# A change to a kernel

A Trainium2 kernel in raw Bass. Each change is traced through the code before it is run; then its result is given, and at the end why.

## The inputs

From the reference program:

~~~python
kernel_name = 'mk_vit_tower_cls_d1_tok_img512_r4_086c2f'
~~~

The reference program's inputs, by name, type and shape:

~~~text
x: float32 [64, 2, 104, 104]
cls_tok: float32 [1, 1, 128]
L0_tok_gamma: float32 [10, 104, 104]
L0_tok_beta: float32 [10, 104, 104]
L0_tok_W: float32 [128, 10, 8, 8]
L0_tok_b: float32 [128]
L0_attn_Wq: float32 [128, 128]
L0_attn_Wk: float32 [128, 128]
L0_attn_Wv: float32 [128, 128]
L0_attn_memory0: float32 [128, 128]
L0_ffn_W: float32 [7, 160, 160]
L0_ffn_b: float32 [7, 160]
~~~

## The kernel

This version passes the check below. Parts that the changes do not touch are left out, as marked.

~~~python
from contextlib import ExitStack
import concourse.bass as bass
from concourse import mybir
F32 = mybir.dt.float32
F32R = mybir.dt.float32r
ALU = mybir.AluOpType
ACT = mybir.ActivationFunctionType
AX = mybir.AxisListType
P = 128
B = 64
E = 128
S = 104
HALF = 4
N = S // (2 * HALF)
PATCHES = N * N
SHIFTS = 5
LR = 0.01
LN_EPS = 1e-5
TOK_EPS = 1e-7
PIXELS = 2 * SHIFTS * S * S
TILES = (PATCHES + 1) // 2
PER_GROUP = 4
GROUPS = (TILES + PER_GROUP - 1) // PER_GROUP
TOKENS = 2 * PER_GROUP
COLS = TOKENS * B
EARLY = 5
EARLY_SHIFTS = 2
LEAD = 2
START = -LEAD * PER_GROUP
CONV_END = 71
ROW_SLOTS = 4
ROW = (N + N + 1) * B
RING = 2 * N
G_SLOTS = 10
VALUE_SLOTS = 8
STATE_SLOTS = 8
H_SLOTS = 5
H2_SLOTS = 6
OUT_SLOTS = 6
PRODUCTS = 3
TERM_ROWS = PRODUCTS * TOKENS * 2
STAT_CHUNKS = [(0, 28), (28, 24), (52, 12), (64, 16), (80, 12), (92, 12)]
STATS = [(0, 4, "mid", 3), (100, 4, "mid", 3), (0, 4, "edge", 2), (100, 4, "edge", 2),
         (4, 48, "edge", 3), (52, 48, "edge", 3)] + [(4 * q, 4, "mid", 5) for q in range(1, 25)]
WQ, WK, WV, MEM, IDENT, SAME, BIAS, OWN = range(8)
def tokens_of(g):
    return range(TOKENS * g, min(TOKENS * g + TOKENS, PATCHES))
def tiles_of(g):
    return range(PER_GROUP * g, min(PER_GROUP * g + PER_GROUP, TILES))
def pieces(g):
    cuts, out = [tokens_of(g)[0], tokens_of(g)[-1] + 1], []
    cuts[1:1] = [t for t in tokens_of(g)[1:] if t % RING == 0]
    for a, z in zip(cuts, cuts[1:]):
        mid = a + (z - a + 1) // 2 if z - a > 4 else z
        out += [(a, mid - a)] + ([(mid, z - mid)] if mid < z else [])
    return out
def conv_items(g):
    return [(g, s, a, n) for s in range(SHIFTS) for a, n in pieces(g)]
LATE_ITEMS = [item for g in range(EARLY - 1, GROUPS) for item in conv_items(g) if g >= EARLY or item[1] >= EARLY_SHIFTS]
LATE_COST = [n for _, _, _, n in LATE_ITEMS]
FIRST = (6, 3, 2, 1, 1, 1, 1, 1)
def late_item_step(i):
    if i < sum(FIRST):
        return START + next(k for k in range(len(FIRST)) if i < sum(FIRST[:k + 1]))
    return int(sum(LATE_COST[sum(FIRST):i]) / sum(LATE_COST[sum(FIRST):]) * CONV_END)
ITEM_STEPS = [late_item_step(i) for i in range(len(LATE_ITEMS))]
GROUP_STEP = {g: max(st for (gi, _, _, _), st in zip(LATE_ITEMS, ITEM_STEPS) if gi == g) for g in range(EARLY - 1, GROUPS)}
def last_group_of_row(r):
    return (N * r + N - 1) // TOKENS
TAIL = PER_GROUP * (GROUPS - 4)
BACK = 4
def sum_step(t):
    return t - t % PER_GROUP + 1 + t % PER_GROUP // 2
def add_step(g):
    return PER_GROUP * g + 2 * PER_GROUP - 1
def affine_step(g):
    return add_step(g) + 1 + PER_GROUP
def finish_step(t):
    return affine_step(t // PER_GROUP) + 1 + t % PER_GROUP
LAST = GROUPS - 2
LAST_TILES = range(PER_GROUP * LAST, TILES)
EARLY_ROWS = 4
FIRST_SCALES = (-7, -5, -4, -3, -2)
def scale_step(r, s):
    if r == EARLY_ROWS:
        return FIRST_SCALES[s]
    g = last_group_of_row(r - 2)
    steps = [st for (gi, si, _, _), st in zip(LATE_ITEMS, ITEM_STEPS) if gi == g and si == s]
    return 1 + max(steps)
LATE_SCALES = [(r, s, scale_step(r, s)) for r in range(EARLY_ROWS, N) for s in range(SHIFTS)]
def tower(nc, x_rows, x_windows, first_offsets, gamma, beta, weight, smalls, cls_tok, out, parked):
    with ExitStack() as ctx:
        def sb(name, shape, dtype=F32):
            return ctx.enter_context(nc.sbuf_tensor(name, shape, dtype))
        def pb(name):
            return ctx.enter_context(nc.psum_tensor(name, [P, 512], F32))
        def sem(name):
            return ctx.enter_context(nc.semaphore(name))
# ... lines 99 to 105 left out
        g_t = sb("g_t", [P, G_SLOTS, COLS])
# ... lines 107 to 111 left out
        state = sb("state", [P, STATE_SLOTS, 2, E])
# ... lines 113 to 142 left out
        last_var = sb("last_var", [P, PER_GROUP + 1])
# ... lines 144 to 147 left out
        spare = images[:].rearrange("p r c -> p (r c)")
        width = PER_GROUP * E
        h = [spare[:, i * width:(i + 1) * width] for i in range(H_SLOTS)]
        h2 = [spare[:, (H_SLOTS + i) * width:(H_SLOTS + i + 1) * width] for i in range(H2_SLOTS)]
        result = [spare[:, (H_SLOTS + H2_SLOTS + i) * width:(H_SLOTS + H2_SLOTS + i + 1) * width]
                  for i in range(OUT_SLOTS)]
        conv_ps = [pb("conv0"), pb("conv1")]
        turn_ps = pb("turn")
        vr_ps = pb("vr_ps")
        first_ps = pb("first_ps")
        out_ps = pb("outs")
        dve_ps = pb("dve")
        second_ps = pb("second_ps")
# ... lines 161 to 223 left out
        state_ready = sem("state_ready")
        out_done = sem("out_done")
        h2_ready = sem("h2_ready")
        ln2_stats_ready = sem("ln2_stats_ready")
        ln2_mv_ready = sem("ln2_mv_ready")
        ln2_var_ready = sem("ln2_var_ready")
        ln2_rstd_ready = sem("ln2_rstd_ready")
        ln2_affine_ready = sem("ln2_affine_ready")
        result_ready = sem("result_ready")
        last_three_ready = sem("last_three_ready")
        last_stored = sem("last_stored")
        def tile_no(t):
            return t + 2
        def states_to(t):
            return 1 + 2 * (t + 1)
        def gain_of(t):
            return ln2_gain[:, ln2_col(t):ln2_col(t) + 1]
        def shift_of(t):
            return ln2_shift[:, ln2_col(t):ln2_col(t) + 1]
        def out_bank(g):
            return {LAST - 1: turn_ps, LAST: conv_ps[0], LAST + 1: vr_ps}.get(g, out_ps)
        def turn_bank(g):
            return turn_ps if g <= LAST else conv_ps[0]
        def vr_bank(t):
            return conv_ps[1] if t >= TAIL + PER_GROUP and t % 2 == 0 else vr_ps
        def rho_of(t):
            return last_rstd[:, t - LAST_TILES[0]:t - LAST_TILES[0] + 1] if t in LAST_TILES else rstd[
                :, t // PER_GROUP, t % PER_GROUP:t % PER_GROUP + 1]
        def high_of(g):
            return last_high[:] if g > LAST else g_high[:, g % 2, 0:len(tiles_of(g)) * E]
        def low_of(g):
            return last_low[:] if g > LAST else g_low[:, g % 2, 0:len(tiles_of(g)) * E]
        def ln2_tiles(g):
            return LAST_TILES if g == LAST else tiles_of(g)
        def ln2_part(buf, g):
            return buf[:, g + BACK, PER_GROUP:PER_GROUP + len(ln2_tiles(g)) + (g == 0)]
        def banks_of(t):
            g = t // PER_GROUP
            if g == LAST - 1:
                return turn_ps, conv_ps[0]
            return (conv_ps[1], None) if g > LAST else (first_ps, second_ps)
        def ln2_col(t):
            return t if t < PER_GROUP else t + 1
        def ln2_cols(g):
            return ln2_col(ln2_tiles(g)[0]), ln2_col(ln2_tiles(g)[-1]) + (2 if g == 0 else 1)
        def wait_scaled(eng, s, a, n):
            last = (a + n - 1) // N
            if a // N == 0:
                eng.wait_ge(scaled_first, s + 1)
            if last > 0:
                eng.wait_ge(scaled_rows, SHIFTS * (last - 1) + s + 1)
        def wait_group(eng, g):
            if g < EARLY:
                eng.wait_ge(g_whole, g + 1)
            else:
                eng.wait_ge(g_ready, g + 1)
        def tile_of(buf, slots, t):
            at = (t % PER_GROUP) * E
            return buf[t // PER_GROUP % slots][:, at:at + E]
        def scale_shift(eng, r, s):
            offsets = (r if s < 3 else r - 1) % ROW_SLOTS
            right = N + (s - 1) % 2
            window = rows[:, r % ROW_SLOTS, 0:N] if s == 0 else rows[:, offsets, right:right + N]
            gains = gam[:, s, r * N:r * N + N].unsqueeze(2).to_broadcast([P, N, B])
            at = r % 2 * N
            return eng.tensor_tensor(scaled[:, s, at:at + N], window, gains, ALU.mult)
        block = ctx.enter_context(nc.Block())
        @block.sync
        def _(sp):
            def load_row(r):
                if r >= ROW_SLOTS:
                    sp.wait_ge(scaled_rows, SHIFTS * (r - 3))
                sp.dma_start(rows[:, r % ROW_SLOTS], x_windows[:, r]).then_inc(row_in[r % ROW_SLOTS], 16)
            def load_images(i):
                row, count = STAT_CHUNKS[i]
                sp.dma_start(images[:, row:row + count], x_rows[:, row:row + count]).then_inc(images_in[i], 16)
            def store(g):
                sp.wait_ge(result_ready, g + 1)
                count = len(tiles_of(g))
                block_of = result[g % OUT_SLOTS].rearrange("p (k e) -> p k e", e=E)
                for half in range(2):
                    sp.dma_start(out[:, bass.ds(1 + TOKENS * g + half, count, 2)],
                                 block_of[half * B:half * B + B, 0:count]).then_inc(stored[g % OUT_SLOTS], 16)
            sp.dma_start(gam[:], gamma).then_inc(gamma_in, 16)
            load_row(0)
# ... lines 309 to 352 left out
        def _(pe):
            def conv(item):
# ... lines 355 to 361 left out
                if a + n == tokens_of(g)[-1] + 1:
                    last.then_inc(conv_step, 1)
                    if s == SHIFTS - 1 and g >= EARLY:
                        cols = len(tokens_of(g)) * B
                        pe.matmul(conv_ps[g % 2][:, 0:cols], terms[:, g], own_scales[:, 0:cols], start=False, stop=True,
                                  skip_group_check=True).then_inc(group_done, 1)
            def conv_shifts(g, a, z):
                for item in conv_items(g):
                    if a <= item[1] < z:
                        conv(item)
            def late_conv(t, half):
                share = [i for i, st in enumerate(ITEM_STEPS) if st == t]
                mid = (len(share) + 1) // 2
                for i in share[:mid] if half == 0 else share[mid:]:
                    conv(LATE_ITEMS[i])
            def early(g):
                if g > 0:
                    pe.wait_ge(g_whole, g)
                    pe.wait_ge(h_ready, g)
                pe.matmul(turn_ps[:, 0:COLS], terms[:, g], own_scales[:], start=True, stop=True).then_inc(early_terms, 1)
            def turn(g):
                wait_group(pe, g)
                if 0 < g <= LAST:
                    pe.wait_ge(h_ready, g)
                for i in range(len(tiles_of(g))):
                    last = pe.transpose(turn_bank(g)[:, i * E:i * E + E], g_t[:, g % G_SLOTS, i * E:i * E + E],
                                        small[:, IDENT])
                last.then_inc(turned, 1)
            def vr(t):
                g, at = t // PER_GROUP, (t % PER_GROUP) * E
                pe.wait_ge(low_ready, g + 1)
                pe.wait_ge(vr_ready, tile_no(t) - (2 if t >= TAIL + PER_GROUP else 1))
                for i, (x, w) in enumerate(((low_of(g), w_high), (high_of(g), w_low), (high_of(g), w_high))):
                    last = pe.matmul(vr_bank(t)[:, 0:2 * E], x[:, at:at + E], w[:], start=(i == 0), stop=(i == 2))
                last.then_inc(vr_done, 1)
            def products(g):
                tiles = tiles_of(g)
                pe.wait_ge(vr_ready, tile_no(tiles[-1]))
                for t in tiles:
                    at, slot = (t % PER_GROUP) * E, t % VALUE_SLOTS
                    first_bank, second_bank = banks_of(t)
                    first = pe.matmul(first_bank[:, at:at + E], values[0:B, slot, 0], values[0:B, slot, 1], start=True,
                                      stop=True, skip_group_check=True)
                    if t < TILES - 1:
                        second = pe.matmul(second_bank[:, at:at + E], values[B:P, slot, 0], values[B:P, slot, 1], start=True,
                                           stop=True, skip_group_check=True)
                first.then_inc(first_done, len(tiles))
                if tiles[-1] < TILES - 1:
                    second.then_inc(second_done, len(tiles))
            def reads(g):
                tiles = tiles_of(g)
                for t in tiles:
                    at = (t % PER_GROUP) * E
                    pe.wait_ge(state_ready, min(states_to(t), states_to(TILES - 1) - 1))
                    for half in range(2 if t < TILES - 1 else 1):
                        a = half * B
                        last = pe.matmul(out_bank(g)[a:a + B, at:at + E], g_t[:, g % G_SLOTS, at + a:at + a + B],
                                         state[:, t % STATE_SLOTS, half], start=True, stop=True, skip_group_check=True)
                last.then_inc(out_done, len(tiles))
            def step(t):
                g, i = t // PER_GROUP, t % PER_GROUP
                if t == START:
                    late_conv(t, 0)
                if i == 0 and g + LEAD < GROUPS:
                    turn(g + LEAD)
                if t > START:
                    late_conv(t, 0)
                if t == TAIL - 1:
                    turn(LAST)
                if t + PER_GROUP >= 0:
                    vr(t + PER_GROUP)
                if i == 1 and g + LEAD + 1 < EARLY:
                    early(g + LEAD + 1)
                late_conv(t, 1)
                if i == 0 and g >= 0:
                    if g > 0:
                        pe.wait_ge(state_ready, states_to(t - 1))
                    products(g)
                    if g > 0:
                        pe.wait_ge(h2_ready, tile_no(t - PER_GROUP - 1))
                        reads(g - 1)
            def tail():
                g = TAIL // PER_GROUP
                turn(LAST + 1)
                vr(TAIL + 4)
                pe.wait_ge(state_ready, states_to(TAIL - 1))
                products(g)
                vr(TAIL + 5)
                pe.wait_ge(h2_ready, tile_no(TAIL - PER_GROUP - 1))
                reads(g - 1)
                vr(TAIL + 6)
                vr(TAIL + 7)
                pe.wait_ge(h_ready, GROUPS)
                products(g + 1)
                vr(TAIL + 8)
                vr(TAIL + 9)
                vr(TAIL + 10)
                vr(TAIL + 11)
                pe.wait_ge(h2_ready, tile_no(TAIL - 1))
                reads(g)
                vr(TAIL + 12)
                pe.wait_ge(state_ready, states_to(TAIL + 3))
                products(LAST)
                products(LAST + 1)
                pe.wait_ge(state_ready, states_to(TAIL + 7))
                reads(g + 1)
                reads(LAST)
                reads(LAST + 1)
            pe.wait_ge(weight_in, 16)
            conv_shifts(0, 0, SHIFTS)
            pe.wait_ge(small_in, 16)
            pe.wait_ge(centered, 3)
            pe.matmul(out_ps[:, 0:E], wk_c[:], wq_c[:], start=True, stop=True, skip_group_check=True)
            pe.matmul(out_ps[:, E:2 * E], center[:], small[:, WV], start=True, stop=True,
                      skip_group_check=True).then_inc(products_done, 1)
            pe.matmul(first_ps[:, 0:E], wq_c[:], small[:, MEM], start=True, stop=False, skip_group_check=True)
            pe.wait_ge(gamma_in, 16)
            pe.wait_ge(beta_in, 16)
            pe.wait_ge(ones_ready, 1)
            for blk, ps in enumerate((turn_ps, second_ps)):
                count = P if blk == 0 else PATCHES - P
                for kind, table in enumerate((bet, gam)):
# ... lines 484 to 487 left out
                    if kind == 0:
                        pe.matmul(ps[0:count, 0:E], ones[:, 0:count], small[:, BIAS], start=False, stop=False,
                                  skip_group_check=True)
                last.then_inc(tables_done, 1)
            pe.wait_ge(cls_t_ready, 1)
            pe.wait_ge(w_vr_ready, 2)
            pe.matmul(vr_ps[:, 0:2 * E], cls_t[:], w_vr[:], start=True, stop=True).then_inc(vr_done, 1)
            conv_shifts(1, 0, SHIFTS)
            pe.wait_ge(vr_ready, 1)
            pe.matmul(first_ps[:, 0:E], values[:, VALUE_SLOTS - 1, 0], values[:, VALUE_SLOTS - 1, 1], start=False,
                      stop=True, skip_group_check=True).then_inc(cls_state_done, 1)
            conv_shifts(2, 0, SHIFTS)
            conv_shifts(3, 0, 3)
            pe.wait_ge(sums_ready, 2)
            pe.matmul(out_ps[:, 2 * E:2 * E + 2], small[:, SAME], sums[:], start=True,
                      stop=True).then_inc(image_sums_done, 1)
            conv_shifts(3, 3, SHIFTS)
            pe.wait_ge(scale_cols_ready, 1)
            pe.matmul(out_ps[:, 0:B], scale_cols[:], small[:, IDENT, 0:B], start=True,
                      stop=True).then_inc(scale_rows_done, 1)
            conv_shifts(EARLY - 1, 0, EARLY_SHIFTS)
            pe.wait_ge(own_scales_ready, 1)
            pe.wait_ge(state_ready, 1)
            pe.matmul(out_ps[:, 0:E], cls_t[:], state[:, STATE_SLOTS - 1, 1], start=True,
                      stop=True).then_inc(out_done, 1)
            pe.wait_ge(terms_in, 16 * 2 * PRODUCTS)
            pe.wait_ge(table_low_ready, 2)
# ... lines 515 to 519 left out
        def _(act):
            def group_out(g):
                cols = len(tokens_of(g)) * B
                if g < EARLY:
                    act.wait_ge(conv_step, SHIFTS * (g + 1))
                else:
                    act.wait_ge(group_done, g - EARLY + 1)
                if g >= G_SLOTS:
                    act.wait_ge(out_done, tile_no(tiles_of(g - G_SLOTS)[-1]))
                act.copy(g_t[:, g % G_SLOTS, 0:cols], conv_ps[g % 2][:, 0:cols]).then_inc(g_ready, 1)
            def high(g):
                wait_group(act, g)
                if 2 <= g <= LAST:
                    act.wait_ge(vr_done, tile_no(tiles_of(g - 2)[-1]))
                act.copy(high_of(g), g_t[:, g % G_SLOTS, 0:len(tiles_of(g)) * E]).then_inc(high_ready, 1)
            def rows_out(g):
                act.wait_ge(turned, g + 1)
                if g >= H_SLOTS:
                    act.wait_ge(h2_ready, tile_no(tiles_of(g - H_SLOTS)[-1]))
                cols = len(tiles_of(g)) * E
                act.activation(h[g % H_SLOTS][:, 0:cols], turn_bank(g)[:, 0:cols], ACT.Identity,
                               scale=moments[:, 4:5]).then_inc(h_ready, 1)
            def values_out(t):
                act.wait_ge(vr_done, tile_no(t))
                act.wait_ge(rho_ready, min(t // PER_GROUP, LAST) + 2)
                act.activation(values[:, t % VALUE_SLOTS].rearrange("p a e -> p (a e)"), vr_bank(t)[:, 0:2 * E], ACT.Identity,
                               scale=rho_of(t)).then_inc(vr_ready, 1)
            def finish(t):
                g = t // PER_GROUP
                act.wait_ge(ln2_affine_ready, min(g, LAST) + 1)
                if t == tiles_of(g)[0] and g >= OUT_SLOTS:
                    act.wait_ge(stored[g % OUT_SLOTS], 32 * (g // OUT_SLOTS))
                return act.activation(tile_of(result, OUT_SLOTS, t), tile_of(h2, H2_SLOTS, t), ACT.Identity,
                                      scale=gain_of(t), bias=shift_of(t))
            def finish_next(t):
                last = finish(t)
                if t % PER_GROUP == PER_GROUP - 1:
                    last.then_inc(result_ready, 1)
            def finish_cls():
                act.wait_ge(ln2_affine_ready, 1)
                act.activation(cls_result[:], cls_h2[:], ACT.Identity, scale=ln2_gain[:, PER_GROUP:PER_GROUP + 1],
                               bias=ln2_shift[:, PER_GROUP:PER_GROUP + 1])
            def step(t):
                g, i = t // PER_GROUP, t % PER_GROUP
                if i == 0 and g + LEAD < GROUPS:
                    high(g + LEAD)
                if t < 0 and i == 0:
                    rows_out(g + LEAD)
                if t + PER_GROUP >= 0:
                    values_out(t + PER_GROUP)
                if t >= 0 and i == 0 and g + LEAD < GROUPS:
                    rows_out(g + LEAD)
                if t == finish_step(0):
                    finish_cls()
                for k in range(TILES):
                    if finish_step(k) == t < TAIL - 2:
                        finish_next(k)
                for done, st in GROUP_STEP.items():
                    if st == t:
                        group_out(done)
            def tail():
                rows_out(LAST)
                values_out(TAIL + 4)
                high(LAST)
                rows_out(LAST + 1)
                values_out(TAIL + 5)
                values_out(TAIL + 6)
                values_out(TAIL + 7)
                high(LAST + 1)
                for t in range(TAIL - 15, TAIL - 11):
                    finish_next(t)
                for t in LAST_TILES:
                    values_out(t)
                finish_next(TAIL - 11)
                for t in range(TAIL - 10, TAIL - 8):
                    finish_next(t)
                for t in range(TAIL - 8, LAST_TILES[0]):
                    finish_next(t)
                finish(TILES - 1).then_inc(result_ready, 1)
                act.wait_ge(stored[LAST % OUT_SLOTS], 32 * (LAST // OUT_SLOTS))
                finish(TILES - 2).then_inc(result_ready, 1)
                act.wait_ge(result_ready, LAST + 2)
                act.wait_ge(last_three_ready, 1)
                act.dma_start(out[:, bass.ds(2 + TOKENS * LAST, PER_GROUP, 2)],
                              result[LAST % OUT_SLOTS].rearrange("p (k e) -> p k e", e=E)[B:P]).then_inc(last_stored, 16)
            act.dma_start(cls_col[:], cls_tok.rearrange("(e o) -> e o", o=1)).then_inc(cls_in, 16)
            act.dma_start(cls_h[B:P], cls_tok.partition_broadcast(B)).then_inc(cls_in, 16)
# ... lines 607 to 610 left out
            act.wait_ge(products_done, 1)
            act.copy(w_vr[:, 0:E], out_ps[:, 0:E]).then_inc(w_vr_ready, 1)
            act.mul(w_vr[:, E:2 * E], out_ps[:, E:2 * E], LR).then_inc(w_vr_ready, 1)
            act.wait_ge(w_vr_ready, 2)
            act.copy(w_high[:], w_vr[:]).then_inc(w_high_ready, 1)
# ... lines 616 to 622 left out
            act.activation(values[:, VALUE_SLOTS - 1].rearrange("p a e -> p (a e)"), vr_ps[:, 0:2 * E], ACT.Identity,
                           scale=cls_rho[:]).then_inc(vr_ready, 1)
            for blk in range(2):
                count = P if blk == 0 else PATCHES - P
# ... lines 627 to 629 left out
            act.wait_ge(cls_state_done, 1)
            act.copy(state[:, STATE_SLOTS - 1, 1], first_ps[:, 0:E]).then_inc(state_ready, 1)
            group_out(2)
            act.wait_ge(image_power_ready, 1)
# ... lines 634 to 640 left out
        def _(dve):
            def whole(g):
                dve.wait_ge(early_terms, g + 1)
                dve.wait_ge(g_ready, g + 1)
                dve.tensor_tensor(g_t[:, g % G_SLOTS], turn_ps[:, 0:COLS], g_t[:, g % G_SLOTS],
                                  ALU.add).then_inc(g_whole, 1)
            def ln1_stats_of(t):
                g = t // PER_GROUP
                dve.wait_ge(h_ready, g + 1)
                op = dve.bn_stats(ln1_stats[:, t + 1], tile_of(h, H_SLOTS, t))
                if t == tiles_of(g)[-1]:
                    op.then_inc(ln1_stats_ready, 1)
            def first_state(t):
                dve.wait_ge(first_done, t + 1)
                if t >= STATE_SLOTS:
                    dve.wait_ge(out_done, tile_no(t - STATE_SLOTS))
                dve.wait_ge(state_ready, states_to(t - 1))
                at = (t % PER_GROUP) * E
                dve.tensor_tensor(state[:, t % STATE_SLOTS, 0], banks_of(t)[0][:, at:at + E], state[:, (t - 1) % STATE_SLOTS, 1],
                                  ALU.add).then_inc(state_ready, 1)
            def second_state(t):
                dve.wait_ge(second_done, t + 1)
                dve.wait_ge(state_ready, states_to(t) - 1)
                at = (t % PER_GROUP) * E
                dve.tensor_tensor(state[:, t % STATE_SLOTS, 1], banks_of(t)[1][:, at:at + E], state[:, t % STATE_SLOTS, 0],
                                  ALU.add).then_inc(state_ready, 1)
            def ln1_moments(tiles):
                dve.wait_ge(ln1_stats_ready, tiles[-1] // PER_GROUP + 2)
                for t in tiles:
                    last = dve.bn_aggr(ln1_mv[:, t + 1], ln1_stats[:, t + 1])
                last.then_inc(ln1_mv_ready, 1)
            def ln1_variance(tiles, to):
                a, z = tiles[0] + 1, tiles[-1] + 2
                dve.wait_ge(ln1_mv_ready, min(tiles[0] // PER_GROUP, LAST) + 2)
                dve.tensor_scalar(to, ln1_mv[:, a:z, 1], powers[:, 10:11], moments[:, 3:4], ALU.add,
                                  ALU.mult).then_inc(ln1_var_ready, 1)
            def add_out(t):
                g, at, a = t // PER_GROUP, (t % PER_GROUP) * E, P if t < TILES - 1 else B
                bank = out_bank(g)
                dve.wait_ge(out_done, tile_no(tiles_of(g)[-1]))
                if t % PER_GROUP == 0 and g >= H2_SLOTS:
                    dve.wait_ge(result_ready, g - H2_SLOTS + 1)
                dve.scalar_tensor_tensor(tile_of(h2, H2_SLOTS, t)[0:a], bank[0:a, at:at + E], rho_of(t)[0:a],
                                         tile_of(h, H_SLOTS, t)[0:a], ALU.mult, ALU.add).then_inc(h2_ready, 1)
            def ln2_stats_of(t):
                dve.wait_ge(h2_ready, tile_no(t))
                dve.bn_stats(ln2_stats[:, ln2_col(t)], tile_of(h2, H2_SLOTS, t)).then_inc(ln2_stats_ready, 1)
            def add_cls():
                dve.wait_ge(out_done, 1)
                dve.scalar_tensor_tensor(cls_h2[B:P], out_ps[B:P, 0:E], cls_rho[B:P], cls_h[B:P], ALU.mult,
                                         ALU.add).then_inc(h2_ready, 1)
            def cls_stats():
                dve.wait_ge(h2_ready, 1)
                dve.bn_stats(ln2_stats[:, PER_GROUP], cls_h2[:]).then_inc(ln2_stats_ready, 1)
            def group_stats(g):
                for t in tiles_of(g):
                    ln2_stats_of(t)
            def ln2_moments(g):
                a, z = ln2_cols(g)
                dve.wait_ge(ln2_stats_ready, z)
                for c in range(a, z):
                    last = dve.bn_aggr(ln2_mv[:, c], ln2_stats[:, c])
                last.then_inc(ln2_mv_ready, 1)
            def ln2_variance(g):
                a, z = ln2_cols(g)
                dve.wait_ge(ln2_mv_ready, g + 1)
                dve.tensor_scalar(ln2_part(var, g), ln2_mv[:, a:z, 1], LN_EPS, None, ALU.add).then_inc(ln2_var_ready, 1)
            def ln2_affine(g):
                a, z = ln2_cols(g)
                if g < LAST - BACK:
                    dve.wait_ge(rho_ready, g + BACK + 2)
                else:
                    dve.wait_ge(ln2_rstd_ready, g - (LAST - BACK) + 1)
                dve.scalar_tensor_tensor(ln2_gain[:, a:z], unit[:, 0:z - a], 1.0, ln2_part(rstd, g), ALU.mult, ALU.add)
                dve.scalar_tensor_tensor(ln2_shift[:, a:z], ln2_mv[:, a:z, 0], -1.0, ln2_part(rstd, g), ALU.mult,
                                         ALU.mult).then_inc(ln2_affine_ready, 1)
            def step(t):
                g, i = t // PER_GROUP, t % PER_GROUP
                ahead = g + LEAD
                fresh = [] if ahead >= GROUPS else list(tiles_of(ahead)[0:3] if i == 1 else tiles_of(ahead)[3:] if i == 2 else [])
                for k in range(TILES):
                    if sum_step(k) == t:
                        first_state(k)
                        if fresh:
                            ln1_stats_of(fresh.pop(0))
                        if k < TILES - 1:
                            second_state(k)
                        if fresh:
                            ln1_stats_of(fresh.pop(0))
                for k in fresh:
                    ln1_stats_of(k)
                if t == -3:
                    add_cls()
                if t == -2:
                    cls_stats()
                for k in range(GROUPS):
                    if add_step(k) == t - 1:
                        group_stats(k)
                for k in range(GROUPS):
                    if add_step(k) == t:
                        for m in tiles_of(k):
                            add_out(m)
                for k in range(GROUPS):
                    if add_step(k) == t - 1:
                        ln2_moments(k)
                        ln2_variance(k)
                if i == 2 and ahead < GROUPS:
                    ln1_moments(tiles_of(ahead))
                    ln1_variance(tiles_of(ahead), var[:, ahead, 0:PER_GROUP])
                if i == 2 and ahead + 1 < EARLY:
                    whole(ahead + 1)
                for k in range(GROUPS):
                    if affine_step(k) == t:
                        ln2_affine(k)
            def tail():
# ... lines 756 to 764 left out
                ln1_stats_of(LAST_TILES[2])
                first_state(TAIL + 1)
                ln1_stats_of(LAST_TILES[3])
                second_state(TAIL + 1)
                ln1_stats_of(LAST_TILES[4])
                first_state(TAIL + 2)
                ln2_affine(g - 2)
                second_state(TAIL + 2)
                ln1_moments(LAST_TILES)
                first_state(TAIL + 3)
                ln1_variance(LAST_TILES, last_var[:])
                add_out(TAIL - 4)
                second_state(TAIL + 3)
                add_out(TAIL - 3)
                first_state(TAIL + 4)
                add_out(TAIL - 2)
                second_state(TAIL + 4)
                add_out(TAIL - 1)
                first_state(TAIL + 5)
                ln2_stats_of(TAIL - 4)
                second_state(TAIL + 5)
                ln2_stats_of(TAIL - 3)
                first_state(TAIL + 6)
                ln2_stats_of(TAIL - 2)
                second_state(TAIL + 6)
                ln2_stats_of(TAIL - 1)
                first_state(TAIL + 7)
                ln2_moments(g - 1)
                second_state(TAIL + 7)
                ln2_variance(g - 1)
                first_state(LAST_TILES[0])
                add_out(TAIL)
                second_state(LAST_TILES[0])
                add_out(TAIL + 1)
                first_state(LAST_TILES[1])
                add_out(TAIL + 2)
                second_state(LAST_TILES[1])
                add_out(TAIL + 3)
                first_state(LAST_TILES[2])
                ln2_affine(g - 1)
                second_state(LAST_TILES[2])
                ln2_stats_of(TAIL)
                first_state(LAST_TILES[3])
                ln2_stats_of(TAIL + 1)
                second_state(LAST_TILES[3])
                ln2_stats_of(TAIL + 2)
                first_state(LAST_TILES[4])
                ln2_stats_of(TAIL + 3)
                ln2_moments(g)
                ln2_variance(g)
                for t in tiles_of(g + 1):
                    add_out(t)
                group_stats(g + 1)
                ln2_affine(g)
                ln2_moments(g + 1)
                ln2_variance(g + 1)
                for t in LAST_TILES:
                    add_out(t)
                for t in LAST_TILES[0:3]:
                    ln2_stats_of(t)
                ln2_affine(g + 1)
                for t in LAST_TILES[3:5]:
                    ln2_stats_of(t)
                ln2_moments(LAST)
                ln2_variance(LAST)
                ln2_affine(LAST)
                dve.wait_ge(ln2_affine_ready, LAST + 1)
                dve.wait_ge(stored[LAST % OUT_SLOTS], 32 * (LAST // OUT_SLOTS))
                for t in LAST_TILES[0:3]:
                    last = dve.tensor_scalar(tile_of(result, OUT_SLOTS, t), tile_of(h2, H2_SLOTS, t), gain_of(t),
                                             shift_of(t), ALU.mult, ALU.add)
                last.then_inc(last_three_ready, 1)
            dve.memset(zeros[:], 0.0).then_inc(zeros_ready, 1)
            dve.memset(cls_t[:], 0.0).then_inc(cls_padded, 1)
# ... lines 839 to 852 left out
            for i, w in enumerate((WQ, WK)):
                dve.bn_stats(w_stats[:, i], small[:, w]).then_inc(weight_stats_done, 1)
            dve.tensor_scalar(center[:], small[:, IDENT], -1.0 / E, None, ALU.add).then_inc(centered, 1)
            dve.wait_ge(weight_stats_done, 2)
            for i in range(2):
# ... lines 858 to 867 left out
            dve.wait_ge(ln1_mv_ready, 1)
            dve.tensor_scalar(cls_var[:], ln1_mv[:, 0, 1:2], LN_EPS, None, ALU.add).then_inc(ln1_var_ready, 1)
            for i, (row, count) in enumerate(STAT_CHUNKS):
                dve.wait_ge(images_in[i], 16)
# ... lines 872 to 893 left out
            dve.wait_ge(stats_step, 2)
            dve.tensor_reduce(sums[:, 0:1], stat_tmp[:, 0], AX.X, ALU.add).then_inc(sums_ready, 1)
            dve.tensor_tensor(stat_tmp[:, 1], stats[:, :, 1], stat_tmp[:, 0], ALU.mult).then_inc(stats_step, 1)
            dve.wait_ge(stats_step, 3)
            dve.tensor_tensor(stat_tmp[:, 0], weighted, stat_tmp[:, 1], ALU.add).then_inc(stats_step, 1)
            dve.wait_ge(stats_step, 4)
            dve.tensor_reduce(sums[:, 1:2], stat_tmp[:, 0], AX.X, ALU.add).then_inc(sums_ready, 1)
            both = out_ps[:, 2 * E:2 * E + 2]
            dve.wait_ge(image_sums_done, 1)
# ... lines 903 to 926 left out
        def _(pool):
            def scale(r, s):
                if s == 0:
                    pool.wait_ge(row_in[r % ROW_SLOTS], 16 * (r // ROW_SLOTS + 1))
                if r >= 2:
                    pool.wait_ge(conv_step, SHIFTS * last_group_of_row(r - 2) + s + 1)
                scale_shift(pool, r, s).then_inc(scaled_rows, 1)
            def low(g):
                pool.wait_ge(high_ready, g + 1)
                pool.tensor_tensor(low_of(g), g_t[:, g % G_SLOTS, 0:len(tiles_of(g)) * E], high_of(g),
                                   ALU.subtract).then_inc(low_ready, 1)
            def power(g):
                back, cols = g - BACK, PER_GROUP
                pool.wait_ge(ln1_var_ready, g + 2)
                if back >= 0:
                    pool.wait_ge(ln2_var_ready, back + 1)
                    cols = 2 * PER_GROUP + (back == 0)
                pool.tensor_tensor(rstd[:, g, 0:cols], var[:, g, 0:cols], powers[:, 0:cols], ALU.pow).then_inc(rho_ready, 1)
            def ln2_power(g):
                pool.wait_ge(ln2_var_ready, g + 1)
                pool.tensor_tensor(ln2_part(rstd, g), ln2_part(var, g), powers[:, 0:len(ln2_tiles(g))],
                                   ALU.pow).then_inc(ln2_rstd_ready, 1)
            def step(t):
                g, i = t // PER_GROUP, t % PER_GROUP
                if i == 0 and g + LEAD < GROUPS:
                    low(g + LEAD)
                if i == 3 and g + LEAD < GROUPS:
                    power(g + LEAD)
                for r, s, st in LATE_SCALES:
                    if st == t:
                        scale(r, s)
            def tail():
                ln2_power(LAST - 4)
                low(LAST)
                pool.wait_ge(ln1_var_ready, LAST + 2)
                pool.tensor_tensor(last_rstd[:], last_var[:], powers[:, 0:PER_GROUP + 1], ALU.pow).then_inc(rho_ready, 1)
                low(LAST + 1)
                ln2_power(LAST - 3)
                ln2_power(LAST - 2)
                ln2_power(LAST - 1)
                ln2_power(LAST)
            pool.memset(powers[:, 0:9], -0.5)
            pool.memset(powers[:, 9:10], 0.5).then_inc(consts_ready, 1)
            for a, z in ((0, 2), (2, 4), (4, 6), (6, len(STATS))):
                _, n_rows, cols, w = STATS[a]
                count = n_rows * (S - 2 * HALF if cols == "mid" else 2 * HALF)
                pool.memset(stat_w[:, 0, 2 * a:2 * z], float(w * count // 2))
                last = pool.memset(stat_w[:, 1, 2 * a:2 * z], float(w))
            last.then_inc(consts_ready, 1)
            pool.wait_ge(consts_ready, 2)
            pool.wait_ge(ln1_var_ready, 1)
            pool.tensor_tensor(cls_rho[:], cls_var[:], powers[:, 0:1], ALU.pow).then_inc(rho_ready, 1)
            pool.wait_ge(gamma_in, 16)
            for r in range(1, EARLY_ROWS):
                for s in range(SHIFTS):
                    if r == EARLY_ROWS - 1 and s == 2:
                        pool.wait_ge(image_var_ready, 1)
                        pool.tensor_tensor(moments[:, 4:6], moments[:, 3:4].to_broadcast([P, 2]), powers[:, 8:10],
                                           ALU.pow).then_inc(image_power_ready, 1)
# ... lines 986 to 989 left out
def kernel(x, cls_tok, L0_tok_gamma, L0_tok_beta, L0_tok_W, L0_tok_b, L0_attn_Wq, L0_attn_Wk, L0_attn_Wv,
# ... lines 991 to 994 left out
    def windows(a):
        m = a.shape[0]
        a = a.reshape(m, 2, N, 2, HALF, N, 2, HALF)
        return a.transpose(3, 6, 1, 4, 7, 0, 2, 5).reshape(P, m, N, N)
# ... lines 999 to 1011 left out
    smalls[0:TERM_ROWS, OWN, 0:TOKENS] = np.tile(np.repeat(np.eye(TOKENS), 2, axis=0), (PRODUCTS, 1))
# ... lines 1013 to 1024 left out
    for name, a in arrays.items():
        in_map[name] = np.ascontiguousarray(a)
        args.append(nc.dram_tensor(name, in_map[name].shape, F32, kind="ExternalInput").ap())
    args.append(nc.dram_tensor("out", (B, PATCHES + 1, E), F32, kind="ExternalOutput").ap())
    args.append(nc.dram_tensor("parked", (PATCHES, 2, 2, E), F32, kind="Internal").ap())
# ... lines 1030 to 1032 left out
~~~

## The check

Each version is built for the chip and then run in the instruction-level simulator with its race detector on. The run must end, and the outputs must be finite and agree with the reference within bounds. A version can fail by a data race, a semaphore race, a deadlock, NaN or inf, wrong values, a read of memory that it has not written, or a refusal by the build. The simulator fills memory that was never written with NaN and refuses most reads of bytes that still belong to an earlier tile.

## Change 1, to the kernel above

~~~diff
--- before.py
+++ after.py
@@ -151,6 +151,8 @@
         h2 = [spare[:, (H_SLOTS + i) * width:(H_SLOTS + i + 1) * width] for i in range(H2_SLOTS)]
         result = [spare[:, (H_SLOTS + H2_SLOTS + i) * width:(H_SLOTS + H2_SLOTS + i + 1) * width]
                   for i in range(OUT_SLOTS)]
+        at = (H_SLOTS + H2_SLOTS + OUT_SLOTS) * width
+        last_state = spare[:, at:at + len(LAST_TILES) * 2 * E].rearrange("p (k a e) -> p k a e", a=2, e=E)
         conv_ps = [pb("conv0"), pb("conv1")]
         turn_ps = pb("turn")
         vr_ps = pb("vr_ps")
@@ -231,6 +233,8 @@
         ln2_affine_ready = sem("ln2_affine_ready")
         result_ready = sem("result_ready")
         last_three_ready = sem("last_three_ready")
+        out_scaled = sem("out_scaled")
+        pool_h2_ready = sem("pool_h2_ready")
         last_stored = sem("last_stored")
         def tile_no(t):
             return t + 2
@@ -240,12 +244,17 @@
             return ln2_gain[:, ln2_col(t):ln2_col(t) + 1]
         def shift_of(t):
             return ln2_shift[:, ln2_col(t):ln2_col(t) + 1]
-        def out_bank(g):
-            return {LAST - 1: turn_ps, LAST: conv_ps[0], LAST + 1: vr_ps}.get(g, out_ps)
+        def out_bank(t):
+            g = t // PER_GROUP
+            if g >= LAST:
+                return conv_ps[0] if t < LAST_TILES[2] else vr_ps
+            return turn_ps if g == LAST - 1 else out_ps
         def turn_bank(g):
             return turn_ps if g <= LAST else conv_ps[0]
         def vr_bank(t):
             return conv_ps[1] if t >= TAIL + PER_GROUP and t % 2 == 0 else vr_ps
+        def state_of(t, half):
+            return last_state[:, t - LAST_TILES[0], half] if t in LAST_TILES else state[:, t % STATE_SLOTS, half]
         def rho_of(t):
             return last_rstd[:, t - LAST_TILES[0]:t - LAST_TILES[0] + 1] if t in LAST_TILES else rstd[
                 :, t // PER_GROUP, t % PER_GROUP:t % PER_GROUP + 1]
@@ -415,9 +424,14 @@
                     pe.wait_ge(state_ready, min(states_to(t), states_to(TILES - 1) - 1))
                     for half in range(2 if t < TILES - 1 else 1):
                         a = half * B
-                        last = pe.matmul(out_bank(g)[a:a + B, at:at + E], g_t[:, g % G_SLOTS, at + a:at + a + B],
-                                         state[:, t % STATE_SLOTS, half], start=True, stop=True, skip_group_check=True)
-                last.then_inc(out_done, len(tiles))
+                        last = pe.matmul(out_bank(t)[a:a + B, at:at + E], g_t[:, g % G_SLOTS, at + a:at + a + B],
+                                         state_of(t, half), start=True, stop=True, skip_group_check=True)
+                    if t == LAST_TILES[1]:
+                        last.then_inc(out_done, 2)
+                if g < LAST:
+                    last.then_inc(out_done, PER_GROUP)
+                if g > LAST:
+                    last.then_inc(out_done, 3)
             def step(t):
                 g, i = t // PER_GROUP, t % PER_GROUP
                 if t == START:
@@ -447,22 +461,19 @@
                 pe.wait_ge(state_ready, states_to(TAIL - 1))
                 products(g)
                 vr(TAIL + 5)
+                vr(TAIL + 6)
                 pe.wait_ge(h2_ready, tile_no(TAIL - PER_GROUP - 1))
                 reads(g - 1)
-                vr(TAIL + 6)
                 vr(TAIL + 7)
                 pe.wait_ge(h_ready, GROUPS)
                 products(g + 1)
-                vr(TAIL + 8)
-                vr(TAIL + 9)
-                vr(TAIL + 10)
-                vr(TAIL + 11)
-                pe.wait_ge(h2_ready, tile_no(TAIL - 1))
-                reads(g)
-                vr(TAIL + 12)
+                for t in LAST_TILES:
+                    vr(t)
                 pe.wait_ge(state_ready, states_to(TAIL + 3))
                 products(LAST)
                 products(LAST + 1)
+                pe.wait_ge(h2_ready, tile_no(TAIL - 1))
+                reads(g)
                 pe.wait_ge(state_ready, states_to(TAIL + 7))
                 reads(g + 1)
                 reads(LAST)
@@ -555,6 +566,11 @@
                 last = finish(t)
                 if t % PER_GROUP == PER_GROUP - 1:
                     last.then_inc(result_ready, 1)
+            def out_copy(t):
+                g, at = t // PER_GROUP, (t % PER_GROUP) * E
+                act.wait_ge(out_done, tile_no(tiles_of(g)[-1]))
+                act.activation(tile_of(h2, H2_SLOTS, t), out_bank(t)[:, at:at + E], ACT.Identity,
+                               scale=rho_of(t)).then_inc(out_scaled, 1)
             def finish_cls():
                 act.wait_ge(ln2_affine_ready, 1)
                 act.activation(cls_result[:], cls_h2[:], ACT.Identity, scale=ln2_gain[:, PER_GROUP:PER_GROUP + 1],
@@ -583,17 +599,21 @@
                 high(LAST)
                 rows_out(LAST + 1)
                 values_out(TAIL + 5)
+                high(LAST + 1)
                 values_out(TAIL + 6)
+                finish_next(TAIL - 15)
                 values_out(TAIL + 7)
-                high(LAST + 1)
-                for t in range(TAIL - 15, TAIL - 11):
+                finish_next(TAIL - 14)
+                finish_next(TAIL - 13)
+                for t in LAST_TILES[0:4]:
+                    values_out(t)
+                finish_next(TAIL - 12)
+                values_out(TILES - 1)
+                for t in range(TAIL - 11, TAIL - 7):
                     finish_next(t)
-                for t in LAST_TILES:
-                    values_out(t)
-                finish_next(TAIL - 11)
-                for t in range(TAIL - 10, TAIL - 8):
-                    finish_next(t)
-                for t in range(TAIL - 8, LAST_TILES[0]):
+                for t in tiles_of(LAST - 1):
+                    out_copy(t)
+                for t in range(TAIL - 7, LAST_TILES[0]):
                     finish_next(t)
                 finish(TILES - 1).then_inc(result_ready, 1)
                 act.wait_ge(stored[LAST % OUT_SLOTS], 32 * (LAST // OUT_SLOTS))
@@ -652,18 +672,16 @@
                     op.then_inc(ln1_stats_ready, 1)
             def first_state(t):
                 dve.wait_ge(first_done, t + 1)
-                if t >= STATE_SLOTS:
+                if STATE_SLOTS <= t < LAST_TILES[0]:
                     dve.wait_ge(out_done, tile_no(t - STATE_SLOTS))
                 dve.wait_ge(state_ready, states_to(t - 1))
                 at = (t % PER_GROUP) * E
-                dve.tensor_tensor(state[:, t % STATE_SLOTS, 0], banks_of(t)[0][:, at:at + E], state[:, (t - 1) % STATE_SLOTS, 1],
-                                  ALU.add).then_inc(state_ready, 1)
+                dve.tensor_tensor(state_of(t, 0), banks_of(t)[0][:, at:at + E], state_of(t - 1, 1), ALU.add).then_inc(state_ready, 1)
             def second_state(t):
                 dve.wait_ge(second_done, t + 1)
                 dve.wait_ge(state_ready, states_to(t) - 1)
                 at = (t % PER_GROUP) * E
-                dve.tensor_tensor(state[:, t % STATE_SLOTS, 1], banks_of(t)[1][:, at:at + E], state[:, t % STATE_SLOTS, 0],
-                                  ALU.add).then_inc(state_ready, 1)
+                dve.tensor_tensor(state_of(t, 1), banks_of(t)[1][:, at:at + E], state_of(t, 0), ALU.add).then_inc(state_ready, 1)
             def ln1_moments(tiles):
                 dve.wait_ge(ln1_stats_ready, tiles[-1] // PER_GROUP + 2)
                 for t in tiles:
@@ -676,14 +694,17 @@
                                   ALU.mult).then_inc(ln1_var_ready, 1)
             def add_out(t):
                 g, at, a = t // PER_GROUP, (t % PER_GROUP) * E, P if t < TILES - 1 else B
-                bank = out_bank(g)
-                dve.wait_ge(out_done, tile_no(tiles_of(g)[-1]))
+                bank = out_bank(t)
+                dve.wait_ge(out_done, tile_no(LAST_TILES[1] if t in LAST_TILES[0:2] else TILES - 1 if g >= LAST else tiles_of(g)[-1]))
                 if t % PER_GROUP == 0 and g >= H2_SLOTS:
                     dve.wait_ge(result_ready, g - H2_SLOTS + 1)
                 dve.scalar_tensor_tensor(tile_of(h2, H2_SLOTS, t)[0:a], bank[0:a, at:at + E], rho_of(t)[0:a],
                                          tile_of(h, H_SLOTS, t)[0:a], ALU.mult, ALU.add).then_inc(h2_ready, 1)
             def ln2_stats_of(t):
-                dve.wait_ge(h2_ready, tile_no(t))
+                if t // PER_GROUP == LAST - 1:
+                    dve.wait_ge(pool_h2_ready, 1)
+                else:
+                    dve.wait_ge(h2_ready, tile_no(t if t < LAST_TILES[0] else t - PER_GROUP))
                 dve.bn_stats(ln2_stats[:, ln2_col(t)], tile_of(h2, H2_SLOTS, t)).then_inc(ln2_stats_ready, 1)
             def add_cls():
                 dve.wait_ge(out_done, 1)
@@ -768,63 +789,60 @@
                 second_state(TAIL + 1)
                 ln1_stats_of(LAST_TILES[4])
                 first_state(TAIL + 2)
-                ln2_affine(g - 2)
+                ln1_moments(LAST_TILES)
                 second_state(TAIL + 2)
-                ln1_moments(LAST_TILES)
+                ln1_variance(LAST_TILES, last_var[:])
                 first_state(TAIL + 3)
-                ln1_variance(LAST_TILES, last_var[:])
                 add_out(TAIL - 4)
                 second_state(TAIL + 3)
                 add_out(TAIL - 3)
+                ln2_affine(g - 2)
+                add_out(TAIL - 2)
+                add_out(TAIL - 1)
                 first_state(TAIL + 4)
-                add_out(TAIL - 2)
+                ln2_stats_of(TAIL - 4)
                 second_state(TAIL + 4)
-                add_out(TAIL - 1)
+                ln2_stats_of(TAIL - 3)
                 first_state(TAIL + 5)
-                ln2_stats_of(TAIL - 4)
+                ln2_stats_of(TAIL - 2)
                 second_state(TAIL + 5)
-                ln2_stats_of(TAIL - 3)
+                ln2_stats_of(TAIL - 1)
                 first_state(TAIL + 6)
-                ln2_stats_of(TAIL - 2)
+                ln2_moments(g - 1)
                 second_state(TAIL + 6)
-                ln2_stats_of(TAIL - 1)
+                ln2_variance(g - 1)
                 first_state(TAIL + 7)
-                ln2_moments(g - 1)
                 second_state(TAIL + 7)
-                ln2_variance(g - 1)
                 first_state(LAST_TILES[0])
+                second_state(LAST_TILES[0])
+                first_state(LAST_TILES[1])
+                ln2_affine(g - 1)
+                second_state(LAST_TILES[1])
                 add_out(TAIL)
-                second_state(LAST_TILES[0])
+                first_state(LAST_TILES[2])
                 add_out(TAIL + 1)
-                first_state(LAST_TILES[1])
+                second_state(LAST_TILES[2])
                 add_out(TAIL + 2)
-                second_state(LAST_TILES[1])
+                first_state(LAST_TILES[3])
                 add_out(TAIL + 3)
-                first_state(LAST_TILES[2])
-                ln2_affine(g - 1)
-                second_state(LAST_TILES[2])
+                second_state(LAST_TILES[3])
                 ln2_stats_of(TAIL)
-                first_state(LAST_TILES[3])
-                ln2_stats_of(TAIL + 1)
-                second_state(LAST_TILES[3])
-                ln2_stats_of(TAIL + 2)
+                add_out(LAST_TILES[0])
                 first_state(LAST_TILES[4])
-                ln2_stats_of(TAIL + 3)
+                add_out(LAST_TILES[1])
+                for t in range(TAIL + 1, TAIL + 4):
+                    ln2_stats_of(t)
                 ln2_moments(g)
+                for t in LAST_TILES[2:5]:
+                    add_out(t)
                 ln2_variance(g)
-                for t in tiles_of(g + 1):
-                    add_out(t)
                 group_stats(g + 1)
+                ln2_moments(g + 1)
                 ln2_affine(g)
-                ln2_moments(g + 1)
                 ln2_variance(g + 1)
                 for t in LAST_TILES:
-                    add_out(t)
-                for t in LAST_TILES[0:3]:
                     ln2_stats_of(t)
                 ln2_affine(g + 1)
-                for t in LAST_TILES[3:5]:
-                    ln2_stats_of(t)
                 ln2_moments(LAST)
                 ln2_variance(LAST)
                 ln2_affine(LAST)
@@ -942,6 +960,9 @@
                     pool.wait_ge(ln2_var_ready, back + 1)
                     cols = 2 * PER_GROUP + (back == 0)
                 pool.tensor_tensor(rstd[:, g, 0:cols], var[:, g, 0:cols], powers[:, 0:cols], ALU.pow).then_inc(rho_ready, 1)
+            def add_outs(g):
+                pool.wait_ge(out_scaled, PER_GROUP)
+                pool.tensor_tensor(h2[g % H2_SLOTS], h2[g % H2_SLOTS], h[g % H_SLOTS], ALU.add).then_inc(pool_h2_ready, 1)
             def ln2_power(g):
                 pool.wait_ge(ln2_var_ready, g + 1)
                 pool.tensor_tensor(ln2_part(rstd, g), ln2_part(var, g), powers[:, 0:len(ln2_tiles(g))],
@@ -958,10 +979,11 @@
             def tail():
                 ln2_power(LAST - 4)
                 low(LAST)
+                low(LAST + 1)
                 pool.wait_ge(ln1_var_ready, LAST + 2)
                 pool.tensor_tensor(last_rstd[:], last_var[:], powers[:, 0:PER_GROUP + 1], ALU.pow).then_inc(rho_ready, 1)
-                low(LAST + 1)
                 ln2_power(LAST - 3)
+                add_outs(LAST - 1)
                 ln2_power(LAST - 2)
                 ln2_power(LAST - 1)
                 ln2_power(LAST)
~~~

### Trace

1. Inventory, in diff order. Constants: N=13, PATCHES=169, TILES=85, GROUPS=22, LAST=20, LAST_TILES=80..84, TAIL=72, `tile_no(t)`=t+2, `states_to(t)`=2t+3.
 - New view `last_state` on `spare`, columns 8704 to 9984.
 - New semaphores `out_scaled`, `pool_h2_ready`.
 - `out_bank` now takes a tile: 80, 81 in `conv_ps[0]`; 82..84 in `vr_ps`; group 19 in `turn_ps`. New `state_of`.
 - PE `reads`: increments of `out_done` regrouped. PE tail: `vr(78)` goes before `reads(17)`, `reads(18)` after `products(21)`.
 - ACT: `out_copy` for tiles 76..79; the tail is reordered.
 - DVE: `first_state` drops its slot wait for t>=80; waits of `add_out` and `ln2_stats_of` change; the tail is reordered, `add_out(76..79)` is gone.
 - Pool: `add_outs(19)` added, `low(21)` moved before the `last_rstd` power.

2. Space and bytes of `last_state`. `width`=512, so the start is 17*512=8704 and the length 5*2*128=1280. The declaration of `images` is left out; `STAT_CHUNKS` covers rows 0..103 and a row is S=104 wide by the input geometry, giving 10816 columns, so 9984 fits. The printed views `h`, `h2`, `result` end at 8704. The writers of `last_state` are DVE adds after state 79, long after the image statistics. Readers use the same `state_of`. Each of `first_state(80..84)` and `second_state(80..83)` writes before its read, and `reads` never takes half 1 of tile 84.

3. Does the removed wait in `first_state` expose an old state? Tiles 72..75 lie in slots 0..3 and 76..79 in slots 4..7. The wait remains for t<80: `first_state(76)` wants `out_done`>=70 and `first_state(79)` >=73; `reads(17)` gives 73. Tiles 80 and later touch no slot of `state` except the read `state_of(79, 1)`, slot 7. So the late `reads(18)` still finds slots 0..3 intact.

4. Count of `out_done`. It starts with 1 for cls, then 4 per group 0..19, ending at 81=`tile_no(79)`. In `reads(20)`, tile 81 adds 2, giving 83=`tile_no(81)`; group 20 adds nothing at its end. `reads(21)` adds 3, giving 86=`tile_no(84)`. `add_out(80)` and `add_out(81)` wait 83; 82, 83, 84 wait 86; group 18 waits 77. The matmuls of 82 and 83 have no increment of their own. The Trainium skill's TensorE page states that matmuls start and complete in program order, so the increment on 84 covers them.

5. Do PSUM banks collide?
 - `conv_ps[0]`: `turn(21)`, read by `rows_out(21)`; `products(19)` waits `h_ready`>=22. Its DVE readers end with `second_state(79)`; `reads(80)` waits `states_to(80)`=163, beyond that. DVE then reads columns of 80 and 81 after 83, while PE writes only `vr_ps`.
 - `vr_ps`: the last value product there is `vr(83)`; `products(20)` waits `vr_ready`>=85=`tile_no(83)`, so ACT has read it before `reads(82)`. Columns 256:384, 384:512 and 0:128 for 82, 83, 84 are disjoint, and no one reads until 86.
 - `turn_ps`: `reads(19)` waits state 161, so `first_state(79)` is over. Afterwards only ACT `out_copy` reads it, after 81.
 - `first_ps`, `second_ps`: `products(20)` waits state 153=`states_to(75)`, the last reader of group 18. Group 19 used other banks. `products(21)` goes to `conv_ps[1]` after `vr_ready`>=86.
 - `out_ps`: `reads(18)` waits `h2_ready`>=73, so `add_out(71)` has read it.

6. Does `vr(78)` moved forward overrun a bank? It waits `vr_ready`>=78=`tile_no(76)`, the previous `conv_ps[1]` reader. ACT issues `values_out(76)` early in its tail. `vr(79)` waits 79, tile 77 on `vr_ps`. Value slots: 80..84 reuse slots 0..4, whose readers are `products(18)` and, for slot 4, `products(19)`; PE issues both before `vr(80)`, and matmuls complete in order. This closes.

7. `out_copy` and `add_outs`. ACT writes h2[19%6=1], all 512 columns in four tiles, `rho_of` being `rstd[:, 19, ...]`, already awaited by `values_out(76)` (`rho_ready`>=21). The former owner is group 13; its finishes ran on ACT in the steps, its last at `finish_step(55)`=68, and its DVE statistics precede `ln2_affine(13)`. Pool waits `out_scaled`>=4 and adds h[19%5=4]; `rows_out(19)` precedes on ACT, and no later `rows_out` takes slot 4. Operands are SBUF only, so the rule that GpSimd cannot touch PSUM is kept. ACT reads PSUM, writes SBUF: legal.

8. Who still counts on `h2_ready` for group 19? After group 18 it is 77. `add_out(80..84)` brings 78..82. `ln2_stats_of(80)` waits `tile_no(76)`=78 and tile 84 waits 82: exact. Tiles 76..79 wait `pool_h2_ready`>=1. PE asks at most 73 and `rows_out(21)` asks 69. ACT `finish(76)` is covered by `ln2_affine_ready`>=20, which follows DVE statistics after the Pool add.

9. h2 reuse. `add_out(72)` waits `result_ready`>=13, `add_out(80)` >=15 (group 14), `add_out(84)` >=16 (group 15). ACT completes group 14 with `finish_next(59)` and group 15 with `finish_next(63)`, both before `out_copy`.

10. Do the reorders close a cycle? ACT: `rows_out(21)`, `values_out(77)`, `high(21)`, then values 78. `low(21)` needs only that `high`. The `last_rstd` power needs `ln1_var_ready`>=22, given by DVE between `second_state(74)` and `first_state(75)`, which needs `h_ready` 22 and `products(18)`. Values 80 need it; PE reaches `vr(80)` after `products(19)`, independent of that. Good.
 ACT finishes 61..64 need `ln2_affine(16)`, issued after `add_out(69)`, fed by `reads(17)`. It waits the first `ln2_rstd_ready`, Pool's first tail instruction. `out_copy` needs 81, thus states through 79, none of which depends on later ACT work. Pool blocks in `add_outs` before `ln2_power(18)`; the DVE asks for that power only in `ln2_affine(18)`, after `reads(19)` has been enabled. `ln2_affine(17)` needs the power issued before `add_outs`. `first_state(84)` stands behind `add_out(80)`, which needs only states through 81. PE waiting for state 84 has already signalled 83.
 The opening of the DVE tail is partly left out; `ln2_affine(15)` and `ln2_variance(16)` are not printed and the diff does not alter them.

11. LN2 counters. `ln2_moments(18)` wants `ln2_stats_ready`>=77, met after tile 75; `ln2_moments(19)` wants 81 after 79; LAST wants 86 after 84. `ln2_variance(18)` wants mv 19, then 19 wants 20. Affines run 17, 18, 19, 20 against `ln2_rstd_ready` 2, 3, 4, 5: Pool's order matches. Tile 84 statistics read all 128 partitions; the upper half holds finite data of group 15.

12. Weighing. No count, bank, slot or wait chain is left open. The riskiest new access is Pool's in-place add on h2[1] between ACT's writes and DVE's statistics; `pool.wait_ge(out_scaled, PER_GROUP)` and `dve.wait_ge(pool_h2_ready, 1)` close both sides. The remaining doubt is unprinted uses of `spare`. The forecast is a pass.

Verdict before the run: it passes the check (chance of passing: 88 in 100).

### Result

The version passed the check. It also gave the right result on a Trainium2 chip.

## Why change 1 passed

A near version failed with a data race:

~~~text
PsumBankConflict: PSUM bank conflict (core 0): DVE READ(conv0) and the earlier PE WRITE(conv0) both use PSUM bank 0, partitions 0-31, and nothing orders them: the earlier instruction is PE instruction #958 and engine DVE is only synchronized with PE instructions through #953.
Prior Instruction I-1762 :  PE Matmult wait:S[state_ready]>=169 out=[dt.float32@conv0_set+384:[[512, 64], [1, 128]]] in=[dt.float32@images_set+9472:[[10816, 128], [1, 128]], dt.float32@g_t_set+384:[[5120, 128], [1, 64]]] start_tensor_calc=True stop_tensor_calc=True tile_size=(128, 64) tile_position=(0, 0) 
[cut]
~~~

From that version to this one (the hunks that bear on the fault; one other is left out):

~~~diff
--- before.py
+++ after.py
@@ -245,6 +245,9 @@
         def shift_of(t):
             return ln2_shift[:, ln2_col(t):ln2_col(t) + 1]
-        def out_bank(g):
-            return {LAST - 1: turn_ps, LAST: conv_ps[0], LAST + 1: vr_ps}.get(g, out_ps)
+        def out_bank(t):
+            g = t // PER_GROUP
+            if g >= LAST:
+                return conv_ps[0] if t < LAST_TILES[2] else vr_ps
+            return turn_ps if g == LAST - 1 else out_ps
         def turn_bank(g):
             return turn_ps if g <= LAST else conv_ps[0]
@@ -422,10 +425,12 @@
                     for half in range(2 if t < TILES - 1 else 1):
                         a = half * B
-                        last = pe.matmul(out_bank(g)[a:a + B, at:at + E], g_t[:, g % G_SLOTS, at + a:at + a + B],
+                        last = pe.matmul(out_bank(t)[a:a + B, at:at + E], g_t[:, g % G_SLOTS, at + a:at + a + B],
                                          state_of(t, half), start=True, stop=True, skip_group_check=True)
-                    if g >= LAST:
-                        last.then_inc(out_done, 1)
+                    if t == LAST_TILES[1]:
+                        last.then_inc(out_done, 2)
                 if g < LAST:
-                    last.then_inc(out_done, len(tiles))
+                    last.then_inc(out_done, PER_GROUP)
+                if g > LAST:
+                    last.then_inc(out_done, 3)
             def step(t):
                 g, i = t // PER_GROUP, t % PER_GROUP
@@ -690,6 +695,6 @@
             def add_out(t):
                 g, at, a = t // PER_GROUP, (t % PER_GROUP) * E, P if t < TILES - 1 else B
-                bank = out_bank(g)
-                dve.wait_ge(out_done, tile_no(t if t in LAST_TILES else tiles_of(g)[-1]))
+                bank = out_bank(t)
+                dve.wait_ge(out_done, tile_no(LAST_TILES[1] if t in LAST_TILES[0:2] else TILES - 1 if g >= LAST else tiles_of(g)[-1]))
                 if t % PER_GROUP == 0 and g >= H2_SLOTS:
                     dve.wait_ge(result_ready, g - H2_SLOTS + 1)
@@ -823,13 +828,13 @@
                 second_state(LAST_TILES[3])
                 ln2_stats_of(TAIL)
+                add_out(LAST_TILES[0])
                 first_state(LAST_TILES[4])
+                add_out(LAST_TILES[1])
                 for t in range(TAIL + 1, TAIL + 4):
                     ln2_stats_of(t)
                 ln2_moments(g)
-                for t in LAST_TILES[0:2]:
+                for t in LAST_TILES[2:5]:
                     add_out(t)
                 ln2_variance(g)
-                for t in LAST_TILES[2:5]:
-                    add_out(t)
                 group_stats(g + 1)
                 ln2_moments(g + 1)
~~~

The place most exposed is the last reads: PE still writes tiles 82 to 84 while DVE starts `add_out(80)`. The PSUM page of the Trainium skill states that PE writing and DVE reading one bank and quadrant together collide even at different columns, so a wait on a tile's own columns is not enough.

The near version kept tiles 80 to 83 in `conv_ps[0]`, raised `out_done` by one per tile and let `add_out` wait `tile_no(t)`. Its message fits. The PE write at `conv0_set+384`, after `state_ready` 169 = `states_to(83)` and from `images_set+9472` = 8704 + 3*256, is tile 83, half 0. With two matmuls per tile, #953 is likely the second of tile 80, so the reader is likely `add_out(80)`.

Here `return conv_ps[0] if t < LAST_TILES[2] else vr_ps` moves tiles 82 and 83 out. `if t == LAST_TILES[1]` adds 2 only after tile 81, so `out_done` goes from 81 to 83, the value that `add_out(80)` and `add_out(81)` both await. Tiles 82 to 84 are read at 86, after the last matmul. The kernel before the change used one bank for group 20 and waited for its last tile.

The trace in hindsight. The forecast was right. Steps 4 and 5 decided it: 83 means both matmul pairs in `conv_ps[0]` are done, and "PE writes only `vr_ps`" afterwards.

Step 10 is false in "ACT finishes 61..64 need `ln2_affine(16)`": tiles 61 to 63 are group 15 and wait `ln2_affine_ready` 16, given by `ln2_affine(15)`; only tile 64 waits 17. The conclusion stands.

Step 10 also rested on the left-out opening of the DVE tail. The pass settles, for the simulator, the doubts of steps 2 and 12 about `spare`; the message's row stride 10816 agrees with step 2's inferred size. The separate chip run gave the right result.

To carry over. When completion counts are split more finely than a PSUM bank, check that the reader waits for every write to that bank and quadrant that PE can make without first waiting for the reader, not only for its own columns.
